# A change to a kernel

A Trainium2 kernel in Tile. Each change is traced through the code before it is run; then its result is given, and at the end why.

## The inputs

From the reference program:

~~~python
kernel_name = 'mk_adaln_ffn_d2_seqx_r8_8a9123'
~~~

The reference program's inputs, by name, type and shape:

~~~text
x: float32 [128, 32, 256]
itok_B_0_6: int32 [128]
itok_B_1_198: int32 [128]
L0_cond_W: float32 [256, 256]
L0_cond_A: float32 [8, 16, 256]
L0_cond_Bm: float32 [8, 256, 16]
L0_cond_scalings: float32 [8]
L0_ffn_gate_w: float32 [8, 256]
L0_ffn_w1: float32 [8, 128, 256]
L0_ffn_w2: float32 [8, 256, 128]
L0_ffn_w3: float32 [8, 128, 256]
L0_ffn_ws1: float32 [128, 256]
L0_ffn_ws2: float32 [256, 128]
L0_ffn_ws3: float32 [128, 256]
L1_cond_weights: float32 [200, 32, 32]
L1_ffn_w_up: float32 [512, 256]
L1_ffn_w_down: float32 [256, 512]
~~~

## The kernel

This version passes the check below. Parts that the changes do not touch are left out, as marked.

~~~python
from contextlib import ExitStack, nullcontext
from functools import partial
import concourse.bass as bass
import concourse.tile as tile
from concourse import mybir
from concourse._compat import with_exitstack
F32 = mybir.dt.float32
F16 = mybir.dt.float16
BF16 = mybir.dt.bfloat16
I32 = mybir.dt.int32
AF = mybir.ActivationFunctionType
ALU = mybir.AluOpType
AX = mybir.AxisListType
P = 128
D = 256
B, T = 128, 32
NT = B * T // P
GT = 4
NG = NT // GT
GB = GT * P // T
E = 8
FF = 512
EPS = 1e-5
QB = 127.0
MAGIC = 12582912.0
HALF = 1536.0
NSLOT = 71
NSURE = 64
REG = 2 * B * T
MID = range(3, 6)
NFULL = 16
NIDLE = 11
XROWS = E * REG + NFULL * P
PROW = D + E
ROW = PROW + E
NY = 2 * B * T
WCOL = 3 * D
SHARED1 = 6
C_ID, C_H, C_HS = 0, 128, 256
NCONST = C_HS + P
C_A, C_S, C_E16, C_N16 = 0, 2 * P, 2 * P + E, 2 * P + 2 * E
C_W = C_N16 + 2
C_B, C_TRI = C_W + 2 * PROW, C_W + 3 * PROW
C_U = C_TRI + E * E
C_EREG, C_EW, C_I = C_U + P, C_U + P + E, C_U + P + 2 * E
C_T2 = C_I + NSLOT
NPROJ = C_T2 + NT
@with_exitstack
def tile_kernel(
    ctx: ExitStack,
    tc: tile.TileContext,
    x: bass.AP,
    xT_: bass.AP,
    idx0: bass.AP,
    idx1: bass.AP,
    router: bass.AP,
    proj_: bass.AP,
    experts: bass.AP,
    shared_: bass.AP,
    cw: bass.AP,
    updown: bass.AP,
    consts: bass.AP,
    out: bass.AP,
):
    nc = tc.nc
    PSUM = bass.MemoryType.PSUM
    xt = x.rearrange("b t d -> (b t) d").rearrange("(g n p) d -> g p n d", p=P, n=GT)
    ot = out.rearrange("b t d -> (b t) d").rearrange("(g n p) d -> g p n d", p=P, n=2)
    cpool = ctx.enter_context(tc.tile_pool(name="cpool", bufs=1))
    small = ctx.enter_context(tc.tile_pool(name="small", bufs=3))
    psum = ctx.enter_context(tc.tile_pool(name="psum", bufs=2, space=PSUM))
    def bank(tag, name, shape=(P, 512), dtype=F32):
        return psum.tile(list(shape), dtype, tag=tag, name=name)
    turn = [0]
    def evac(dst, src):
        turn[0] += 1
        if turn[0] % 2:
            nc.vector.tensor_copy(dst, src)
        else:
            nc.scalar.copy(dst, src)
    cst = cpool.tile([P, NCONST], F32, name="cst")
    ident = cst[:, C_ID : C_ID + P]
    had = cst[:, C_H : C_H + P]
    hads = cst[:, C_HS : C_HS + P]
    xT = [
        cpool.tile([P, 2, GT * P], F32, tag="x", name=f"xT{g}", bufs=NG) for g in range(NG)
    ]
    bd = cpool.tile([P, NT, P], F32, name="bd")
    upT = cpool.tile([P, 2, FF], BF16, name="upT")
    dnT = cpool.tile([P, 4, D], BF16, name="dnT")
    ones = cpool.tile([P, P], F32, name="ones")
    half = cpool.tile([P, 1], F32, name="half")
    idh = cpool.tile([P, P], F16, name="idh")
    kc = cpool.tile([P, 2, 2], F32, name="kc")
    dram = ctx.enter_context(tc.tile_pool(name="dram", bufs=1, space=bass.MemoryType.DRAM))
    xs = dram.tile([XROWS, ROW], F32, name="xs")
    yt = dram.tile([NY, D], F32, name="yt")
    cs = dram.tile([B, T * T], F32, name="cs")
    work1 = ctx.enter_context(tc.tile_pool(name="work1", bufs=2))
    last = cpool.tile([P, GT, ROW], F32, name=f"hc{NG - 1}")
    ws = cpool.tile([P, WCOL], F32, name="ws")
    ws13 = ws[:, : 2 * D].rearrange("p (k i f) -> p k i f", k=2, i=2)
    ws2T = ws[:, 2 * D :]
    xg = []
    t = {}
    def turn_tokens(tag, k, g):
        t["pt", k, g] = pt = bank(tag, f"pt_h{g}_{k}")
        for n in range(GT):
            nc.tensor.transpose(
                pt[:, n * P : (n + 1) * P], hc[g][:, n, k * P : (k + 1) * P], ident
            )
    def copy_turned(copy, k, g):
        if ("hT", g) not in t:
            t["hT", g] = work1.tile([P, 2, GT * P], F32, tag="hT", name=f"hT{g}")
        copy(t["hT", g][:, k], t["pt", k, g])
    def shared_gate(i, k, g):
        if k == 0:
            t["pgs", i, g] = bank("m", f"pgs{g}_{i}")
        nc.tensor.matmul(
            t["pgs", i, g], ws13[:, k, i], t["hT", g][:, k], start=(k == 0), stop=(k == 1)
        )
    def shared_silu(g):
        t["sils", g] = work1.tile([P, 512], F32, tag="xa", name=f"sils{g}", bufs=4)
        nc.scalar.activation(t["sils", g], t["pgs", 0, g], AF.Silu)
    def shared_hidden(g):
        t["hids", g] = work1.tile([P, 512], F32, tag="xa", name=f"hids{g}", bufs=4)
        nc.vector.tensor_tensor(t["hids", g], t["pgs", 1, g], t["sils", g], ALU.mult)
    def shared_out(h, g):
        t["pos", h, g] = po = bank("o", f"pos{g}_{h}", (P, 2, D))
        for i in range(2):
            n = 2 * h + i
            nc.tensor.matmul(
                po[:, i], t["hids", g][:, n * P : (n + 1) * P], ws2T, start=True, stop=True
            )
    def shared_add(h, g):
        v = xg[g][:, 2 * h : 2 * h + 2]
        nc.vector.tensor_tensor(v, t["pos", h, g], v, ALU.add)
    def shared_up(g):
        for k in range(2):
            turn_tokens("t", k, g)
            copy_turned(evac, k, g)
        for i in range(2):
            for k in range(2):
                shared_gate(i, k, g)
        shared_silu(g)
        shared_hidden(g)
    def shared_down(g):
        for h in range(2):
            shared_out(h, g)
            shared_add(h, g)
    def shared(gs, amid=None):
        for i, g in enumerate(gs):
            shared_up(g)
            if i:
                shared_down(gs[i - 1])
            if i == 2 and amid is not None:
                amid()
        return gs[-1]
    with tc.tile_pool(name="moe", bufs=1) as moe:
        hc = [
            last if g == NG - 1 else moe.tile([P, GT, ROW], F32, name=f"hc{g}") for g in range(NG)
        ]
        wall = moe.tile([P, E * WCOL], F32, name="wall")
        cum = moe.tile([P, NG + 2, E], BF16, name="cum")
        onb = moe.tile([P, P], BF16, name="onb")
        upper = moe.tile([P, P], BF16, name="upper")
        oh = moe.tile([P, NSLOT, E], F32, name="oh")
        tab = moe.tile([P, 2, NSLOT], I32, name="tab")
        many = moe.tile([P, 1], I32, name="many")
        with tc.tile_pool(name="stage", bufs=1) as stage:
            i0 = stage.tile([P, B], I32, name="i0")
            i1 = stage.tile([B, 1], I32, name="i1")
            wc = stage.tile([B, T * T], F32, name="wc")
            ud = stage.tile([P, 2, 1024], F32, name="ud")
            rt = stage.tile([P, 2 * (D + P + E)], F32, name="rt")
            wn = rt[:, : 2 * D].rearrange("p (c d) -> p c d", c=2)
            bn = rt[:, 2 * D : 2 * D + 2 * P].rearrange("p (c d) -> p c d", c=2)
            GW = rt[:, 2 * D + 2 * P :].rearrange("p (c e) -> p c e", c=2)
            pj = stage.tile([P, NPROJ], F32, name="pj")
            AT = pj[:, C_A : C_A + 2 * P].rearrange("p (c d) -> p c d", c=2)
            WT = pj[:, C_W : C_W + 2 * PROW].rearrange("p (c d) -> p c d", c=2)
            BT = pj[:, C_B : C_B + PROW]
            sb = pj[:, C_S : C_S + E]
            tri = pj[:, C_TRI : C_TRI + E * E].rearrange("p (e j) -> p e j", j=E)
            nc.sync.dma_start(pj[:, :C_W], proj_[:, :C_W])
            nc.scalar.dma_start(i0, idx0)
            nc.sync.dma_start(xT[0], xT_[0])
            nc.scalar.dma_start(i1, idx1.rearrange("(b o) -> b o", o=1))
            nc.sync.dma_start(rt, router)
            nc.sync.dma_start(pj[:, C_W:], proj_[:, C_W:])
            for g in range(1, NG):
                nc.sync.dma_start(xT[g], xT_[g])
                if g == 4:
                    nc.sync.dma_start(cst, consts)
            nc.sync.dma_start(ws, shared_)
            nc.sync.dma_start(wall[:, : E * WCOL // 2], experts[:, : E * WCOL // 2])
            nc.sync.dma_start(wall[:, E * WCOL // 2 :], experts[:, E * WCOL // 2 :])
            nc.sync.dma_start(ud, updown)
            zeros = stage.tile([P, ROW], F32, name="zeros")
            cnt = stage.tile([P, E], F32, name="cnt")
            rank_mid = stage.tile([P, len(MID) * GT, E], F32, name="rank_mid")
            row_mid = stage.tile([P, len(MID) * GT, E], F32, name="row_mid")
            span = stage.tile([P, 2, E], F32, name="span")
            taken = stage.tile([P, E], F32, name="taken")
            start = stage.tile([P, E], F32, name="start")
            idle = stage.tile([P, GT * P], BF16, name="idle")
            nc.vector.memset(idle, 0.0)
            with tc.manual_schedule(engines={mybir.EngineType.PE}):
                pi = bank("m", "pidle")
                for _ in range(NIDLE):
                    nc.tensor.matmul(pi, idle[:, :P], idle, start=True, stop=True)
            nc.gpsimd.memset(zeros, 0.0)
            nc.gpsimd.memset(cum[:, 0], 0.0)
            nc.gpsimd.memset(onb, 1.0)
            nc.gpsimd.memset(ones, 1.0)
            nc.gpsimd.memset(half, HALF)
            nc.gpsimd.memset(bd, 0.0)
            def router_columns():
                pt = bank("t", "pt_gw")
                for k in range(3):
                    for c in range(2):
                        nc.tensor.matmul(
                            pt[:, k * E : (k + 1) * E],
                            wn[:, c, k * P : (k + 1) * P]
                            if k < 2
                            else bn[:, c],
                            GW[:, c],
                            start=(c == 0),
# ... lines 229 to 234 left out
            scol = stage.tile([P, 1], F32, name="scol")
            stmp = stage.tile([P, E], F32, name="stmp")
            mask = stage.tile([P, B], F32, name="mask")
# ... lines 238 to 242 left out
            def adapt(g):
                pa = bank("x", f"pa{g}")
                for k in range(2):
                    nc.tensor.matmul(pa, AT[:, k], xT[g][:, k], start=(k == 0), stop=(k == 1))
                xa = work1.tile([P, GT * P], F32, tag="xa", name=f"xa{g}", bufs=4)
                nc.vector.tensor_tensor(
                    xa.rearrange("p (b t) -> p b t", t=T),
                    pa.rearrange("p (b t) -> p b t", t=T),
                    mask[:, g * GB : (g + 1) * GB].unsqueeze(2).to_broadcast([P, GB, T]),
                    ALU.mult,
                )
                return xa
            def project(g, n, xa):
                cols = slice(n * P, (n + 1) * P)
                ph = bank("tmo"[(GT * g + n) % 3], f"ph{g}_{n}", (P, PROW))
                for k in range(2):
                    nc.tensor.matmul(ph, xT[g][:, k, cols], WT[:, k], start=(k == 0), stop=False)
                nc.tensor.matmul(ph, xa[:, cols], BT, start=False, stop=True)
                nc.scalar.copy(hc[g][:, n, :PROW], ph)
            def route(p, g, tiles):
# ... lines 263 to 265 left out
                s = small.tile([P, m, E], F32, tag="s", name=f"s{p}")
# ... lines 267 to 272 left out
                gt = small.tile([P, m, E, E], F32, tag="gt", name=f"gt{p}")
                eq = small.tile([P, m, E, E], F32, tag="eq", name=f"eq{p}")
                with behind_first():
                    nc.vector.tensor_tensor(gt, sj, se, ALU.is_gt)
                    nc.vector.tensor_tensor(eq, sj, se, ALU.is_equal)
# ... lines 278 to 288 left out
                else:
                    rank = small.tile([P, m, E], F32, tag="rank", name=f"rank{p}")
                    row = small.tile([P, m, E], F32, tag="row", name=f"row{p}")
                nc.vector.tensor_reduce(rank, gt, AX.X, ALU.add)
                chosen = small.tile([P, m, E], BF16, tag="ch", name=f"chosen{p}")
                nc.vector.tensor_scalar(chosen, rank, 2.0, None, ALU.is_lt)
                nc.vector.scalar_tensor_tensor(lg, rank, 2.0, s, ALU.is_lt, ALU.mult)
                to = small.tile([P, m, E], F32, tag="to", name=f"to{p}")
# ... lines 297 to 303 left out
                before = small.tile([P, m, E], BF16, tag="before", name=f"before{p}")
# ... lines 305 to 324 left out
            def dispatch(p, g, n0, m, rank, row):
                pick = small.tile([P, 2, m, E], F32, tag="pick", name=f"pick{p}")
# ... lines 327 to 330 left out
                df = small.tile([P, 2, m], F32, tag="df", name=f"df{p}")
                dest = moe.tile([P, 2, m], I32, name=f"dest{p}")
# ... lines 333 to 336 left out
                for n in range(m):
                    for i in range(2):
                        with ExitStack() as stack:
                            if paused:
                                stack.enter_context(tc.issue_after(paused[-1].ins))
# ... lines 342 to 353 left out
                    if n % 2:
                        most = small.tile([1, 1], I32, tag="most", name=f"most{p}_{n}")
# ... lines 356 to 362 left out
            def behind_first():
                return tc.issue_after(chosen_first[0]) if chosen_first else nullcontext()
            def share():
# ... lines 366 to 368 left out
                lim = stage.tile([P, E], F32, name="lim")
                nt = stage.tile([P, E], F32, name="ntm")
                st = stage.tile([P, E, E], F32, name="stm")
                where = stage.tile([P, E], F32, name="where")
# ... lines 373 to 381 left out
                nc.vector.tensor_tensor(span[:, 1], span[:, 0], nt, ALU.add)
                nc.vector.tensor_scalar(span, span, float(NFULL), None, ALU.min)
                nc.vector.tensor_tensor(taken, span[:, 1], span[:, 0], ALU.subtract)
                nc.vector.tensor_scalar(taken, taken, float(P), None, ALU.mult)
# ... lines 386 to 394 left out
                full = stage.tile([P, n, E], F32, name="full")
                def wide(v):
                    return v.unsqueeze(1).to_broadcast([P, n, E])
# ... lines 398 to 401 left out
            def ternary_weights():
                rs = stage.tile([P, 2], F32, name="rs")
                part = stage.tile([P, 2, 16], F32, name="part")
# ... lines 405 to 416 left out
                wscale = stage.tile([P, 2], F32, name="wscale")
                wrec = stage.tile([P, 2], F32, name="wrec")
                nc.vector.tensor_scalar(wscale, pw, 1.0 / (FF * D), EPS, ALU.mult, ALU.max)
                nc.vector.reciprocal(wrec, wscale)
                k0 = stage.tile([P, 1], F32, name="k0")
# ... lines 422 to 424 left out
                k1 = stage.tile([P, 2], F32, name="k1")
# ... lines 426 to 436 left out
            def slot_table():
# ... lines 438 to 440 left out
                nt = stage.tile([P, E], F32, name="nt")
                nc.vector.tensor_scalar(nt, cnt, 1.0 / P, 127.0 / 256, ALU.mult, ALU.add)
                nc.vector.tensor_scalar(nt, nt, MAGIC, -MAGIC, ALU.add, ALU.add)
                st = stage.tile([P, E, E], F32, name="st")
                left = stage.tile([P, 2, E], F32, name="left")
# ... lines 446 to 450 left out
                base = stage.tile([P, E], F32, name="base")
# ... lines 452 to 454 left out
                ended = stage.tile([P, NSLOT, E], F32, name="ended")
                sums = stage.tile([P, 2, NSLOT], F32, name="sums")
                for v, lo, n in ((span, 0, NFULL), (left, NFULL, NSLOT - NFULL)):
                    it = pj[:, C_I : C_I + n].unsqueeze(2).to_broadcast([P, n, E])
                    part = slice(lo, lo + n)
                    for k, o in enumerate((oh[:, part], ended[:, part])):
                        with behind_first():
                            nc.vector.tensor_tensor(
                                o, it, v[:, k].unsqueeze(1).to_broadcast([P, n, E]), ALU.is_ge
# ... lines 464 to 471 left out
                nc.vector.tensor_copy(many, left[:, 1, E - 1 : E])
                ti = pj[:, C_I : C_I + NSLOT - NFULL]
                inside = stage.tile([P, NSLOT - NFULL], F32, name="inside")
                nc.vector.scalar_tensor_tensor(
                    inside, ti, left[:, 1, E - 1 : E], ti, ALU.is_lt, ALU.mult
                )
                nc.vector.scalar_tensor_tensor(
                    tab[:, 1, NFULL:], inside, float(P), sums[:, 1, NFULL:], ALU.mult, ALU.add
                )
            def pad():
                ends = small.tile([P, E], I32, tag="ends", name="ends")
                nc.vector.tensor_tensor(ends, cnt, pj[:, C_EREG : C_EREG + E], ALU.add)
                rows = nc.values_load_multi_w_load_instructions(
                    ends[0:1, :],
                    engines=[mybir.EngineType.SP],
                    min_val=0,
                    max_val=E * REG - P,
                    skip_runtime_bounds_check_because="a count of at most 4096 past a region's start",
                )[1]
                for e in range(E):
                    ins = nc.sync.dma_start(xs[bass.ds(rows[e], P), :], zeros).ins
                    tc.declare_no_dep(ins, group="xs", reason="no pair has a row of the padding")
                    tc.add_to_no_dep_group("xs", ins)
            def mixes():
                tc.keep_in_program_order(
                    nc.gpsimd.indirect_dma_start(
                        out=wc,
                        out_offset=None,
                        in_=cw.rearrange("s c d -> s (c d)"),
                        in_offset=bass.IndirectOffsetOnAxis(ap=i1, axis=0),
                    )
                )
                nc.sync.dma_start(cs, wc)
                csv = cs.rearrange("(n q) (c d) -> q c n d", q=4, d=T)
                for q in range(4):
                    rows = slice(32 * q, 32 * q + 32)
                    nc.sync.dma_start(bd[rows, :, rows], csv[q])
            parts = [(0, range(0, 2)), (0, range(2, 4)), *((g, range(GT)) for g in range(1, NG))]
            with tc.manual_schedule(engines={mybir.EngineType.PE}):
                xa = adapt(0)
                router_columns()
            nc.vector.tensor_copy(upper, pj[:, C_U : C_U + P])
            for n in range(GT):
                project(0, n, xa)
            for g in range(1, NG):
                xa = adapt(g)
                if g == 1:
                    route(0, *parts[0])
                for n in range(GT):
                    if n == GT - 1:
                        route(g, *parts[g])
                    project(g, n, xa)
                if g == MID[0]:
                    mixes()
            for g in range(NG):
                xg.append(cpool.tile([P, GT, D], F32, tag="x", name=f"x{g}", bufs=NG))
                nc.sync.dma_start(xg[g], xt[g])
            route(NG, *parts[NG])
            tc.keep_in_program_order(nc.vector.tensor_copy(idh, ident))
            slot_table()
            pad()
            left = shared(range(0, SHARED1), ternary_weights)
        tc.no_sync_barrier()
        with tc.tile_pool(name="work2", bufs=3, reuse_waits="tile") as work:
            regs = {}
            why = "a sum over a one-hot row: one of eight columns, or one of 256 starts of tiles"
            def reg(engine, which, j, most):
                key = (engine, j // 16)
                if key not in regs:
                    lo = 16 * (j // 16)
                    regs[key] = nc.values_load_multi_w_load_instructions(
                        tab[0:1, which, lo : min(lo + 16, NSLOT)],
                        engines=[engine],
                        min_val=0,
                        max_val=most,
                        skip_runtime_bounds_check_because=why,
                    )[1]
                return regs[key][j % 16]
            SLOTS = [min(2, NSLOT - lo) for lo in range(0, NSLOT, 2)]
            xts = {}
            def fetch(u):
                xin = work.tile([P, SLOTS[u], ROW], F32, tag="xin", name=f"xin{u}", bufs=6)
                if 2 * u < NFULL:
                    rows = slice(E * REG + 2 * u * P, E * REG + 2 * (u + 1) * P)
                    nc.sync.dma_start(xin, xs[rows].rearrange("(i p) d -> p i d", p=P))
                else:
                    for i in range(SLOTS[u]):
                        r = reg(mybir.EngineType.SP, 1, 2 * u + i, (E * REG) - P)
                        nc.sync.dma_start(xin[:, i], xs[bass.ds(r, P), :])
                xts[u] = xin
            def turn_rows(u):
                m, xin = SLOTS[u], xts[u]
                pt = bank("t", f"pt_s{u}", (P, m, 2, P))
                for i in range(m):
                    for k in range(2):
                        nc.tensor.transpose(
                            pt[:, i, k], xin[:, i, k * P : (k + 1) * P], ident
                        )
                xT = work.tile([P, m, 2, P], F32, tag="xTs", name=f"xTs{u}")
                evac(xT, pt)
                cm = small.tile([P, m, 2, E], F32, tag="cm", name=f"cm{u}")
                c = small.tile([P, m, 2], F32, tag="c", name=f"c{u}", bufs=4)
                to = small.tile([P, m], I32, tag="to2", name=f"to2_{u}", bufs=12)
                nc.vector.tensor_tensor(
                    cm,
                    xin[:, :, D:].rearrange("p i (w e) -> p i w e", e=E),
                    oh[:, 2 * u : 2 * u + m].unsqueeze(2).to_broadcast([P, m, 2, E]),
                    ALU.mult,
                )
                nc.vector.tensor_reduce(c, cm, AX.X, ALU.add)
                nc.vector.tensor_scalar(to, c[:, :, 1], float(NY), None, ALU.add)
                return xT, c, to
            def gate_up(i, u, xT):
                m = SLOTS[u]
                if i == 0:
                    pgs[u] = bank("m", f"pg{u}", (P, m, 2, P))
                w = reg(mybir.EngineType.PE, 0, 2 * u + i, (E - 1) * WCOL)
                for k in range(2):
                    nc.tensor.matmul(
                        pgs[u][:, i].rearrange("p a f -> p (a f)"),
                        xT[:, i, k],
                        wall[:, bass.ds(w + k * D, D)],
                        start=(k == 0),
                        stop=(k == 1),
                    )
            def hide(u, c):
                m, pg = SLOTS[u], pgs.pop(u)
                sil = work.tile([P, m, P], F32, tag="sil", name=f"sil{u}")
                hid = work.tile([P, m, P], F32, tag="hid", name=f"hid{u}")
                for i in range(m):
                    ci = c[:, i, 0:1]
                    nc.scalar.activation(sil[:, i], pg[:, i, 0], AF.Silu, scale=ci)
                    nc.vector.scalar_tensor_tensor(
                        hid[:, i], pg[:, i, 1], ci, sil[:, i], ALU.mult, ALU.mult
                    )
                return hid
            def turn_hidden(u, hid):
                m = SLOTS[u]
                ph = bank("x", f"phd{u}", (P, m, P))
                for i in range(m):
                    nc.tensor.transpose(ph[:, i], hid[:, i], ident)
                hT = work.tile([P, m, P], F32, tag="hidT", name=f"hidT{u}")
                evac(hT, ph)
                return hT
            def down(u, hT, to):
                m = SLOTS[u]
                po = bank("o", f"po{u}", (P, m, D))
                for i in range(m):
                    w = reg(mybir.EngineType.PE, 0, 2 * u + i, (E - 1) * WCOL)
                    nc.tensor.matmul(
                        po[:, i], hT[:, i], wall[:, bass.ds(w + 2 * D, D)], start=True, stop=True
                    )
                y = work.tile([P, m, D], F32, tag="y", name=f"y{u}", bufs=8)
                evac(y, po)
                for i in range(m):
                    ins = nc.gpsimd.indirect_dma_start(
                        out=yt,
                        out_offset=bass.IndirectOffsetOnAxis(ap=to[:, i : i + 1], axis=0),
                        in_=y[:, i],
                        in_offset=None,
                        bounds_check=NY - 1,
                        oob_is_err=False,
                    ).ins
                    tc.declare_no_dep(ins, group="yt", reason="every pair has its own row")
                    tc.add_to_no_dep_group("yt", ins)
            NU = NSURE // 2
            AHEAD = 4
            count = nc.values_load(
                many[0:1, 0:1],
                min_val=0,
                max_val=NSLOT - NFULL,
                skip_runtime_bounds_check_because="a sum of eight counts / 128, rounded up",
            )
            for u in range(AHEAD):
                fetch(u)
            pgs, turned, cols, tos, hids = {}, {}, {}, {}, {}
            def gates(u):
                for i in range(SLOTS[u]):
                    gate_up(i, u, turned[u])
                hids[u] = hide(u, cols[u])
            late, nxt = NU - 2, SHARED1
            ordered = {mybir.EngineType.PE, mybir.EngineType.DVE}
            with tc.manual_schedule(engines=ordered):
                for s in range(NU):
                    if s + AHEAD < NU:
                        fetch(s + AHEAD)
                    turned[s], cols[s], tos[s] = turn_rows(s)
                    if s == 1:
                        shared_down(left)
                    if s < late:
                        if s >= 1:
                            gates(s - 1)
                        if s >= 2:
                            hids[s - 2] = turn_hidden(s - 2, hids[s - 2])
                    else:
                        gate_up(0, s - 1, turned[s - 1])
                        hids[s - 2] = turn_hidden(s - 2, hids[s - 2])
                        gate_up(1, s - 1, turned[s - 1])
                        hids[s - 1] = hide(s - 1, cols[s - 1])
                    for u in range(s - 3, s - 2 if s < late else s - 1):
                        if u in tos and u >= 0:
                            down(u, hids.pop(u), tos.pop(u))
                u = NU - 1
                gate_up(0, u, turned[u])
                hids[u - 1] = turn_hidden(u - 1, hids[u - 1])
                gate_up(1, u, turned[u])
                hids[u] = hide(u, cols[u])
                down(u - 1, hids.pop(u - 1), tos.pop(u - 1))
                turn_tokens("t", 0, nxt)
                copy_turned(nc.vector.tensor_copy, 0, nxt)
                hids[u] = turn_hidden(u, hids[u])
                turn_tokens("t", 1, nxt)
                down(u, hids.pop(u), tos.pop(u))
                copy_turned(nc.scalar.copy, 1, nxt)
            with tc.If(count > NSURE - NFULL):
                for u in range(NU, len(SLOTS)):
                    fetch(u)
                    turned[u], cols[u], tos[u] = turn_rows(u)
                    gates(u)
                    down(u, turn_hidden(u, hids.pop(u)), tos.pop(u))
    G3 = NT // 2
    work = ctx.enter_context(tc.tile_pool(name="work3", bufs=2, reuse_waits="tile"))
    TG = 2 * P
    yv = yt.rearrange("(g n p r) d -> g p n r d", n=2, p=P, r=2)
    def x_of(n):
        return xg[n // GT][:, n % GT]
    BOTH = range(2)
    def load(tiles, g):
        if 0 in tiles:
            t["y2", g] = work.tile([P, 2, 2, D], F32, tag="y2", name=f"y2_{g}", bufs=3)
        part = slice(tiles[0], tiles[-1] + 1)
        nc.sync.dma_start(t["y2", g][:, part], yv[g][:, part])
    def combine(engine, tiles, r, g):
        lo, hi = tiles[0], tiles[-1] + 1
        v = xg[g // 2][:, 2 * (g % 2) + lo : 2 * (g % 2) + hi]
        engine.tensor_tensor(v, v, t["y2", g][:, lo:hi, r], ALU.add)
    def condition(tiles, g):
        if 0 in tiles:
            t["py", g] = bank(place("py", g), f"py{g}", (P, 2, TG))
        pa = t["py", g]
        for i in tiles:
            n = 2 * g + i
            for k in range(2):
                nc.tensor.matmul(
                    pa[:, k, i * P : (i + 1) * P],
                    x_of(n)[:, k * P : (k + 1) * P],
                    bd[:, n],
                    start=True,
                    stop=True,
                )
    def second_half(g):
        t["y1", g] = work.tile([P, TG], F32, tag="y1", name=f"y1_{g}")
        t["yT", g] = work.tile([P, 2, TG], F32, tag="yT", name=f"yT{g}")
        nc.scalar.copy(t["y1", g], t["py", g][:, 1])
    def halves(k, g):
        nc.vector.tensor_tensor(
            t["yT", g][:, k], t["py", g][:, 0], t["y1", g], ALU.subtract if k else ALU.add
        )
    def transform1(i, g):
        if i == 0:
            t["pf", g] = bank("t", f"pf{g}", (P, 2, D))
        for k in range(2):
            nc.tensor.matmul(
                t["pf", g][:, i, k * P : (k + 1) * P],
                t["yT", g][:, k, i * P : (i + 1) * P],
                hads,
                start=True,
                stop=True,
            )
    def largest1(g):
        t["m", g] = small.tile([P, 2], F32, tag="m", name=f"m{g}")
        nc.vector.tensor_reduce(
            t["m", g], t["pf", g], AX.X, ALU.max, apply_absolute_value=True
        )
    def least1(g):
        m = t["m", g]
        nc.vector.scalar_tensor_tensor(m, t["pf", g][:, :, 0], EPS, m, ALU.max, ALU.max)
    def scale1(g):
        t["ms", g] = ms = small.tile([P, 2, 2], F32, tag="ms", name=f"ms{g}")
        for i in range(2):
            nc.vector.tensor_scalar(
                ms[:, 0, i : i + 1],
                t["pf", g][:, i, 0:1],
                t["m", g][:, i : i + 1],
                1.0 / QB,
                ALU.max,
                ALU.mult,
            )
    def inverse1(g):
        nc.vector.reciprocal(t["ms", g][:, 1], t["ms", g][:, 0])
    def worth(g):
        t["s2", g] = s2 = small.tile([P, 2, 2], F32, tag="s2", name=f"s2_{g}", bufs=6)
        nc.gpsimd.tensor_tensor(s2, t["ms", g], t["ms", g], ALU.mult)
        nc.gpsimd.tensor_tensor(s2, s2, kc, ALU.mult)
    def quantize1(i, g):
        if i == 0:
            t["q1", g] = work.tile([P, 2, D], F16, tag="q1", name=f"q1_{g}")
        nc.scalar.activation(
            t["q1", g][:, i],
            t["pf", g][:, i],
            AF.Identity,
            bias=half,
            scale=t["ms", g][:, 1, i : i + 1],
        )
    def turn1(g):
        t["pq", g] = bank("x", f"pq{g}", (P, 2, TG), F16)
        for k in range(2):
            for i in range(2):
                nc.tensor.transpose(
                    t["pq", g][:, k, i * P : (i + 1) * P],
                    t["q1", g][:, i, k * P : (k + 1) * P],
                    idh,
                )
    def integers1(g):
        t["qT", g] = work.tile([P, 2, TG], BF16, tag="qT", name=f"qT{g}")
        nc.scalar.activation(t["qT", g], t["pq", g], AF.Copy, bias=-HALF)
    def up(h, g):
        t["pu", h, g] = pu = bank("m", f"pu{g}_{h}", (P, 2, TG))
        for i in range(2):
            f = 2 * h + i
            for k in range(2):
                nc.tensor.matmul(
                    pu[:, i],
                    upT[:, k, f * P : (f + 1) * P],
                    t["qT", g][:, k],
                    start=(k == 0),
                    stop=(k == 1),
                )
    def relu(h, g):
        t["rl", h, g] = work.tile([P, 2, TG], F32, tag="rl", name=f"rl{g}_{h}", bufs=3)
        nc.scalar.activation(t["rl", h, g], t["pu", h, g], AF.Relu)
    def square(h, g):
        pu = t["pu", h, g]
        if h == 0:
            t["r", g] = work.tile([P, 2, TG], F32, tag="r", name=f"r{g}")
        nc.vector.scalar_tensor_tensor(
            pu if h else t["r", g], pu, 0.0, t["rl", h, g], ALU.max, ALU.mult
        )
    def outermost(k, g):
        if k == 0:
            t["c", g] = work.tile([P, 2, 2, TG], F32, tag="c4", name=f"c{g}")
        pu, r, c = t["pu", 1, g], t["r", g], t["c", g]
        if k == 0:
            nc.vector.tensor_tensor(c[:, 0], pu, r, ALU.add)
        else:
            nc.vector.tensor_tensor(c[:, 1], r, pu, ALU.subtract)
    def outer(engine, k, g):
        if k == 0:
            t["b", g] = work.tile([P, 4, TG], F32, tag="b4", name=f"b{g}")
        c, bv = t["c", g], t["b", g].rearrange("p (s v) t -> p s v t", v=2)
        engine.tensor_tensor(
            bv[:, :, k], c[:, :, 0], c[:, :, 1], ALU.subtract if k else ALU.add
        )
    def transform2(i, g):
        t["pr", i, g] = pr = bank("o", f"pr{g}_{i}", (P, FF))
        for f in range(4):
            nc.tensor.matmul(
                pr[:, f * P : (f + 1) * P],
                t["b", g][:, f, i * P : (i + 1) * P],
                had,
                start=True,
                stop=True,
            )
    def largest2(i, g):
        if i == 0:
            t["m2", g] = small.tile([P, 2], F32, tag="m2", name=f"m2_{g}")
        nc.vector.tensor_scalar(
            t["m2", g][:, i : i + 1],
            t["pr", i, g][:, 0:1],
            1.0 / QB,
            t["s2", g][:, 1, i : i + 1],
            ALU.mult,
            ALU.max,
        )
    def inverse2(tiles, g):
        if 0 in tiles:
            t["sc", g] = small.tile([P, 2], F32, tag="sc2", name=f"sc2_{g}")
        part = slice(tiles[0], tiles[-1] + 1)
        nc.vector.reciprocal(t["sc", g][:, part], t["m2", g][:, part])
    def quantize2(i, g):
        if i == 0:
            t["q2", g] = work.tile([P, 2, FF], F16, tag="q2", name=f"q2_{g}")
        nc.scalar.activation(
            t["q2", g][:, i],
            t["pr", i, g],
            AF.Identity,
            bias=half,
            scale=t["sc", g][:, i : i + 1],
        )
    def dequant(g):
        t["dq", g] = small.tile([P, 2], F32, tag="dq", name=f"dq{g}", bufs=4)
        nc.gpsimd.tensor_tensor(t["dq", g], t["m2", g], t["s2", g][:, 0], ALU.mult)
    def turn2(i, g):
        if i == 0:
            t["pq2", g] = bank("x", f"pq2_{g}", (P, 2, 4, P), F16)
        for f in range(4):
            nc.tensor.transpose(
                t["pq2", g][:, i, f], t["q2", g][:, i, f * P : (f + 1) * P], idh
            )
    def integers2(tiles, g):
        if 0 in tiles:
            t["qT2", g] = work.tile([P, 2, 4, P], BF16, tag="qT2", name=f"qT2_{g}")
        part = slice(tiles[0], tiles[-1] + 1)
        nc.scalar.activation(t["qT2", g][:, part], t["pq2", g][:, part], AF.Copy, bias=-HALF)
    def down2(i, g):
        if i == 0:
            t["pd", g] = bank("t", f"pd{g}", (P, 2, D))
            t["o", g] = work.tile([P, 2, D], F32, tag="o", name=f"o{g}")
        for f in range(4):
            nc.tensor.matmul(
                t["pd", g][:, i], t["qT2", g][:, i, f], dnT[:, f], start=(f == 0), stop=(f == 3)
            )
    def output(i, g):
        nc.vector.scalar_tensor_tensor(
            t["o", g][:, i],
# ... lines 887 to 896 left out
    WORK = {
# ... lines 898 to 941 left out
    FIRST = {
# ... lines 943 to 951 left out
    SECOND = {
# ... lines 953 to 955 left out
    LATE = {
# ... lines 957 to 960 left out
    LAST = {
# ... lines 962 to 967 left out
    SHARED = {
# ... lines 969 to 983 left out
    PLACES = [
# ... lines 985 to 995 left out
    BANKS = {
# ... lines 997 to 1012 left out
    def place(kind, g):
        return "o" if kind == "py" and 1 <= g <= 3 else BANKS[kind][0]
    begun_shared = [(n, SHARED1) for n in ("th0", "th1", "hT0", "hT1")]
    def plan():
        SEM = 6
        SLACK = 10
# ... lines 1019 to 1034 left out
        def path(n):
            if n not in behind:
                whole = {**LAST, **WORK}
                after = [path(m) for m in whole if n in whole[m][4]]
                behind[n] = whole[n][3] + SEM + max(after + [0])
            return behind[n]
# ... lines 1041 to 1052 left out
        def done(n):
            return begun[n] + jobs[n][3] + SEM
# ... lines 1055 to 1094 left out
    engines = {getattr(mybir.EngineType, e) for e in ("PE", "Activation", "DVE", "Pool", "SP")}
    with tc.manual_schedule(engines=engines):
        for what, g in plan():
            what(g)
def _constants():
    import numpy as np
    h = np.ones((1, 1), np.float32)
    while h.shape[0] < P:
        h = np.block([[h, h], [h, -h]])
    c = np.zeros((P, NCONST), np.float32)
    c[:, C_ID : C_ID + P] = np.eye(P)
    c[:, C_H : C_H + P] = h
    c[:, C_HS : C_HS + P] = h / 16.0
    return c
def _patterns(c):
    import numpy as np
    p = np.arange(P)
    e = np.arange(E)
    c[:, C_TRI : C_TRI + E * E] = (e[None, :] < e[:, None]).reshape(1, -1)
    c[:, C_E16 : C_E16 + E] = p[:, None] // 16 == e[None, :]
    c[:, C_N16] = p // 16
    c[:, C_U : C_U + P] = p[:, None] < p[None, :]
    c[:, C_EREG : C_EREG + E] = e[None, :] * REG
    c[:, C_EW : C_EW + E] = e[None, :] * WCOL
    c[:, C_I : C_I + NSLOT] = np.arange(NSLOT)[None, :]
    c[:, C_T2 : C_T2 + NT] = 2 * (np.arange(NT)[None, :] * P + p[:, None]) - NY
# ... lines 1121 to 1157 left out
def kernel(**inputs):
# ... lines 1159 to 1163 left out
    for name, a in _layouts(inputs).items():
        a = np.ascontiguousarray(a)
        arrays[f"in_{name}"] = a
        args.append(
            nc.dram_tensor(f"in_{name}", a.shape, mybir.dt.from_np(a.dtype), kind="ExternalInput").ap()
        )
    args.append(nc.dram_tensor("out_0", (B, T, D), F32, kind="ExternalOutput").ap())
    with tile.TileContext(nc) as tc:
        tile_kernel(tc, *args)
    r = run_bass_kernel_spmd(nc, [arrays], core_ids=[0])
    return r.results[0]["out_0"]
~~~

## The check

Each version is built for the chip and then run in the instruction-level simulator with its race detector on. The run must end, and the outputs must be finite and agree with the reference within bounds. A version can fail by a data race, a semaphore race, a deadlock, NaN or inf, wrong values, a read of memory that it has not written, or a refusal by the build. The simulator fills memory that was never written with NaN and refuses most reads of bytes that still belong to an earlier tile. Tile gives a tile its slot at its first write; tiles of one tag take their slots in the order in which the code first writes them, while other ready work may be reordered; a deadlock over slots is found when the kernel is built.

## Change 1, to the kernel above

~~~diff
--- before.py
+++ after.py
@@ -25,7 +25,7 @@
 MAGIC = 12582912.0
 HALF = 1536.0
 NSLOT = 71
-NSURE = 64
+NSURE = 68
 REG = 2 * B * T
 MID = range(3, 6)
 NFULL = 16
~~~

### Trace

1. The diff has one hunk: `NSURE = 64` becomes 68. Printed readers are `NU = NSURE // 2` (32 to 34) and `tc.If(count > NSURE - NFULL)` (48 to 52). Through `NU` it moves `late`, the fetch limit, the loop bound, the tail's `u` and `range(NU, len(SLOTS))`. Tags reached are xin, xTs, sil, hid, hidT, y, c, cm, to2 and the banks t, m, x, o. No shape or pool size changes.

2. Unit list: `SLOTS = [min(2, NSLOT - lo) for lo in range(0, NSLOT, 2)]` has 36 entries, 35 of size 2 and a last one of size 1 (slot 70). Units 0 to 33 now run always, slots 0 to 67. The If runs units 34 and 35, slots 68 to 70. The tail's `gate_up(1, u, ...)` with u = 33 needs two slots, and `SLOTS[33]` is 2.

3. Condition: `count` is the number of tiles after the 16 full ones. Slots 68 to 70 are needed exactly when 16 + count > 68, so count > 52. The new test matches, and no occupied slot is skipped.

4. There are 8192 pairs, so at least 64 tiles, and with eight roundings up at most 71. Do slots 64 to 67 do harm when they hold no tile? In `slot_table`, `inside` is `(ti < left[:, 1, E - 1]) * ti`, which is zero past the count. The code between that fills `oh` and `sums` is partly left out. `oh` and `ended` begin as `is_ge` comparisons against starts and ends; past the last end both are one for every expert, so a difference gives an all-zero row, in line with the `why` text's one-hot sum.

5. With a zero one-hot row, `cm` is zero for finite input, `c` is zero and `to` is 0 + 8192. The scatter has `bounds_check=NY - 1` and `oob_is_err=False`, limit 8191, so the row is dropped and yt keeps its data. The same path serves empty slots in the version before: 65 tiles would enter its If and run slots 65 to 70 empty.

6. Could an empty slot fetch NaN, which times zero stays NaN? A zero sum gives row 0 of expert 0's region. `pad` puts 128 zero rows at that region's `ends`. If fewer than 128 pairs lie there, pairs and padding together cover rows 0 to 127; otherwise pairs do. This assumes rows are packed from the region's start, which the left-out dispatch lines decide. The weight offset would be 0, expert 0, within `wall`.

7. Registers: `reg` keys on `j // 16`. Slots 64 to 67 use key 4, with lo = 64 and 7 values up to 71. SP first asks for it in `fetch(32)` at s = 28, PE in `gate_up(0, 32)` at s = 33. Both are now outside the If, so the cached values used within it for slots 68 to 70 are loaded on every path. At that point PE still needs only a few of key 3's values, no more than at an earlier boundary of sixteen.

8. Loop by hand, late = 32. At s = 0 only `turn_rows(0)` and `fetch(4)` do work. At s = 16, gates(15), turn_hidden(14), down(13). At s = 31, gates(30), turn_hidden(29), down(28). At s = 32, gate_up 31, turn_hidden(30), and range(29, 31) downs 29 and 30, both turned. At s = 33, gate_up 32, turn_hidden(31), range(30, 32): 30 is already popped from `tos`, so only 31. The tail turns 32, downs 32, then turns and downs 33. Each unit goes down once.

9. Deadlock over slots? `fetch(s + AHEAD)` stops at unit 33; at most five xin tiles are ahead or in use against six slots. Banks have two slots per tag; the tail begins after an even number of units as before. Each added unit has three `evac` calls, six in all, so the alternation of engines in the tail is unchanged. `pgs` pops each unit in `hide` before a third is opened. No wait cycle appears.

10. Races: the added scatters join group "yt", and occupied rows are distinct; empty ones write nothing. Added fetches read xs after its writers through Tile's tracking, like the fetches of units 8 to 31.

11. Weighing: the riskiest new access is the unconditional fetch and scatter of empty slots 64 to 67. It is closed by `inside` and the padding on the read side and by `bounds_check=NY - 1` on the write side, with the left-out slot-table lines as residue. The forecast is a pass.

Verdict before the run: it passes the check (chance of passing: 90 in 100).

### Result

The version passed the check.

## Why change 1 passed

A near version produced NaN or inf:

~~~text
NonfiniteError: yt_83 has 1792 nan elements, 1.3671875%
~~~

From that version to this one:

~~~diff
--- before.py
+++ after.py
@@ -26,5 +26,5 @@
 HALF = 1536.0
 NSLOT = 71
-NSURE = 64
+NSURE = 68
 REG = 2 * B * T
 MID = range(3, 6)
@@ -684,5 +684,5 @@
                 down(u, hids.pop(u), tos.pop(u))
                 copy_turned(nc.scalar.copy, 1, nxt)
-            with tc.If(count > 60):
+            with tc.If(count > NSURE - NFULL):
                 for u in range(NU, len(SLOTS)):
                     fetch(u)
~~~

The easiest place to break is the handover between the unconditional units and the guarded ones. `NU = NSURE // 2` and `tc.If(count > NSURE - NFULL)` both follow `NSURE`. At 68, units 0 to 33 always run slots 0 to 67, and units 34 and 35 (slots 68 to 70) run when `count` exceeds 52. That is exactly when 16 + `count` passes 68, so no occupied slot is skipped. This rule comes from the code.

The near version broke that link. It kept 64 but tested `count > 60`. Its block must run when `count` exceeds 48, yet `NSLOT - NFULL` caps `count` at 55. The test could never be true, so slots 64 to 70 were never scattered into `yt`. The message's 1792 NaN elements are 7 rows of 256. Its percentage gives 131072 elements, the size of one `load` of `yv[g]` for both tiles: 128 × 2 × 2 × 256. So pairs did lie past slot 63 in that run.

Running slots 64 to 67 when empty is kept harmless by `bounds_check=NY - 1` with `oob_is_err=False`: a zero one-hot row gives destination 8192, past 8191. That case is likely sound, but the prints do not show which of these slots were empty here.

On a chip. No chip run of this version is shown, and a pass in the simulator leaves that open.

The trace in hindsight. The forecast was right. Step 3 decided it: the threshold of 52 matches slots 68 to 70, the relation whose loss the near run shows. Steps 4 and 6 rested on left-out lines of `slot_table` and the dispatch code: an all-zero one-hot row for an empty slot, and finite rows at the start of expert 0's region. The pass settles the build, the order of units and the outputs for this input. It does not settle a fetch by an empty slot for other routings (not run). Step 11 ranked that fetch riskiest; the near run bears on the skipped slots that step 3 had closed.

To carry over. When a constant splits work between an unconditional loop and a runtime-guarded remainder, check that the guard becomes true at the first item the loop leaves out, and that the guarded value can reach that threshold.
